# A change to a kernel

A Trainium2 kernel in raw Bass. Each change is traced through the code before it is run; then its result is given, and at the end why.

## The inputs

From the reference program:

~~~python
kernel_name = 'mk_prb_d1_jaxref_r8_989fe9'
_drawn_inputs = setup_inputs
def setup_inputs(seed: int=0):
    np.random.seed(seed)
    _w = jnp.asarray
    def _L0_attn_setup():
        import jax, jax.numpy as jnp
        import numpy as np
        H = 16
        TOPK_RATIO = 0.05
        LN_EPS = 1e-05
        def _layernorm(t, gamma, beta):
            mu = t.mean(-1, keepdims=True)
            var = t.var(-1, keepdims=True)
            return (t - mu) * jax.lax.rsqrt(var + LN_EPS) * gamma + beta
        key = jax.random.key(seed)
        ks = jax.random.split(key, 4)
        B, N, C = (2, 256, 128)
        x = jax.random.normal(ks[0], (B, N, C), dtype=jnp.float32)
        Wqkv = jax.random.normal(ks[1], (3 * C, C), dtype=jnp.float32) * (1.0 / np.sqrt(C))
        Wproj = jax.random.normal(ks[2], (C, C), dtype=jnp.float32) * (1.0 / np.sqrt(C))
        return {'x': x, 'Wqkv': Wqkv, 'bqkv': jnp.zeros((3 * C,), jnp.float32), 'q_gamma': jnp.ones((C // H,), jnp.float32), 'q_beta': jnp.zeros((C // H,), jnp.float32), 'k_gamma': jnp.ones((C // H,), jnp.float32), 'k_beta': jnp.zeros((C // H,), jnp.float32), 'alpha': jnp.full((H,), 0.5, jnp.float32), 'Wproj': Wproj, 'bproj': jnp.zeros((C,), jnp.float32)}
    _L0_attn_in = _L0_attn_setup()
    def _L0_ffn_setup():
        import jax, jax.numpy as jnp
        import numpy as np
        NUM_OPS, B, T, D = (8, 8, 64, 128)
        key = jax.random.key(seed)
        k1, k2, k3, k4 = jax.random.split(key, 4)
        x = jax.random.normal(k1, (B, T, D), dtype=jnp.float32)
        W = jax.random.normal(k2, (NUM_OPS, D, D), dtype=jnp.float32) * 0.02
        b = jnp.zeros((NUM_OPS, D), dtype=jnp.float32)
        logits = 0.001 * jax.random.normal(k3, (NUM_OPS,), dtype=jnp.float32)
        u = jax.random.uniform(k4, (NUM_OPS,), dtype=jnp.float32, minval=1e-06, maxval=1.0 - 1e-06)
        return {'x': x, 'W': W, 'b': b, 'logits': logits, 'u': u}
    _L0_ffn_in = _L0_ffn_setup()
    _d = {'L0_attn_x': _L0_attn_in['x'], 'L0_attn_Wqkv': _L0_attn_in['Wqkv'], 'L0_attn_bqkv': _L0_attn_in['bqkv'], 'L0_attn_q_gamma': _L0_attn_in['q_gamma'], 'L0_attn_q_beta': _L0_attn_in['q_beta'], 'L0_attn_k_gamma': _L0_attn_in['k_gamma'], 'L0_attn_k_beta': _L0_attn_in['k_beta'], 'L0_attn_alpha': _L0_attn_in['alpha'], 'L0_attn_Wproj': _L0_attn_in['Wproj'], 'L0_attn_bproj': _L0_attn_in['bproj'], 'L0_ffn_W': _L0_ffn_in['W'], 'L0_ffn_b': _L0_ffn_in['b'], 'L0_ffn_logits': _L0_ffn_in['logits'], 'L0_ffn_u': _L0_ffn_in['u']}
    _x0 = _d['L0_attn_x']
    _d['L0_attn_x'] = jax.random.normal(jax.random.fold_in(jax.random.key(seed), 1), (32, 256, 128), dtype=_x0.dtype)
    del _x0
    return _d
def setup_inputs(seed=0):
    import zlib
    import numpy as np
    out = dict(_drawn_inputs(seed))
    spreads = {'L0_attn_bqkv': (0.0, 0.1),
     'L0_attn_q_gamma': (1.0, 0.2),
     'L0_attn_q_beta': (0.0, 0.1),
     'L0_attn_k_gamma': (1.0, 0.2),
     'L0_attn_k_beta': (0.0, 0.8),
     'L0_attn_alpha': (0.5, 0.6),
     'L0_attn_bproj': (0.0, 0.1),
     'L0_ffn_b': (0.0, 0.1)}
    factors = {}
    for name, (base, spread) in spreads.items():
        noise = np.random.default_rng([zlib.crc32(name.encode()), seed]).standard_normal(out[name].shape)
        drawn = base * np.exp(spread * noise) if base else spread * noise
        out[name] = jnp.asarray(drawn.astype(out[name].dtype))
    for name, factor in factors.items():
        out[name] = (out[name] * factor).astype(out[name].dtype)
    return out
~~~

## The kernel

This version passes the check below. Parts that the changes do not touch are left out, as marked.

~~~python
from contextlib import ExitStack
import numpy as np
import concourse.bass as bass
from concourse import mybir
F32 = mybir.dt.float32
BF16 = mybir.dt.bfloat16
ALU = mybir.AluOpType
ACT = mybir.ActivationFunctionType
AX_X = mybir.AxisListType.X
P = 128
H = 16
D = 8
C = H * D
N = 256
NT = N // P
TOPK = max(1, int(N * 0.05))
LN_EPS = 1e-5
SUM_EPS = 1e-8
SHARE_MIN = 1e-20
Z_EPS = 1e-6
SIDE_SCALE = float(np.float32(D) ** -0.25)
UNITS = H // 2
TILES = 4
QUADS = H // 4
VW = 32
VA = D + 1
REMOVED = -1.0
HUGE = float(2 ** 40)
PARTS = 3
SLOTS = [(0, 0), (0, 1), (0, 2), (1, 0), (1, 1), (1, 2), (2, 0), (2, 1)]
SLOTS_OF = ((slice(0, 3), slice(3, 6), slice(6, 8)), (slice(0, 8, 3), slice(1, 8, 3), slice(2, 8, 3)))
ROWS = len(SLOTS) * D
POOL_TILES = (3, 3, 3, 3, 4, 3, 3, 3)
POOL_SUM = sum(POOL_TILES)
POOL_UPTO = tuple(sum(POOL_TILES[:v]) for v in range(UNITS + 1))
RING = 8
FIRST = 4
XRING = 4
STEPS = 5
GROUPS = 2 * NT * H
def wait(engine, semaphore, value):
    if isinstance(value, int) and value <= 0:
        return None
    return engine.wait_ge(semaphore, value)
def wait_alone(engine, semaphore, value, passed):
    w = wait(engine, semaphore, value)
    if w is not None:
        w.then_inc(passed, 1)
def build(nc, x, Wqkv, bqkv, q_gamma, q_beta, k_gamma, k_beta, alpha, Wproj, bproj, W, bW, logits, u, y):
    B = x.shape[0]
    OPS = W.shape[0]
    assert x.shape[1:] == (N, C) and 2 * ROWS == P
    for side in range(2):
        for p in range(PARTS):
            assert [parts[side] for parts in SLOTS[SLOTS_OF[side][p]]] == [p] * sum(parts[side] == p for parts in SLOTS)
    scratch = nc.dram_tensor("part_slots", (2, H * ROWS, N), BF16, kind="Internal").ap()
    x_t = x.rearrange("b (t p) c -> b p t c", p=P)
    y_t = y.rearrange("b (t p) c -> b p t c", p=P)
    def exists(batch):
        return not isinstance(batch, int) or 0 <= batch < B
    with ExitStack() as ctx:
        def sb(name, shape, dt=F32):
            return ctx.enter_context(nc.sbuf_tensor(name, shape, dt))
        def ps(name, shape, dt=F32):
            return ctx.enter_context(nc.psum_tensor(name, shape, dt))
        def sem(name):
            return ctx.enter_context(nc.semaphore(name))
        ident = sb("ident", [P, P])
        minus_huge = sb("minus_huge", [P, P], BF16)
        minus_one = sb("minus_one", [P, P], BF16)
# ... lines 71 to 95 left out
        gamma = sb("gamma", [P, 2, H, D])
        beta = sb("beta", [P, 2, H, D])
        mix = sb("mix", [P, 7, H])
        x_sb = sb("x_sb", [P, 2, NT, C])
        stats = sb("stats", [P, NT, 6])
        moments = sb("moments", [P, GROUPS + NT, 2])
        log = sb("log", [P, GROUPS + NT])
        rsqrt = sb("rsqrt", [P, 4, GROUPS + NT])
# ... lines 104 to 107 left out
        qk_raw = sb("qk_raw", [P, NT * 2 * C])
        sq_half = sb("sq_half", [P, NT * 2 * H, 4])
        sq_quarter = sb("sq_quarter", [P, NT * 2 * H, 2])
        qk_a = sb("qk_a", [P, NT * 2 * C])
        qk_b = sb("qk_b", [P, NT * 2 * C])
        qkn = sb("qkn", [P, NT * 2 * C])
        part = sb("part", [P, PARTS, 2, N], BF16)
# ... lines 115 to 147 left out
        score_ps = ps("score_ps", [P, 2, 2, NT, N])
        turn_ps = ps("turn_ps", [P, 2, NT, N])
        pv_ps = ps("pv_ps", [P, 512])
        work_ps = ps("work_ps", [P, 512])
        names = """wqk_loaded wvp_loaded bq_loaded gb_loaded gate_loaded ops_loaded even_x_loaded odd_x_loaded even_res_loaded odd_res_loaded y_stored
            pool_const pool_step gather_ready ident_ready setup_p setup_q gate_step
            wqk_copied w_vpT wvp_copied wqk_ready bqk_ready gb_ready gate_diff gate_logs mix_ready wv_ready bv_ready head_ready bout_ready
            scores_ready top_ready rest_ready next_ready drop_ready e8_ready waits_passed
            exp_done gap_step below_pool below_act turn_ready turn_copied pv_ready pv_copied below_dve half_ready half_copied
            x_stats x_mean rsqrt_step rsqrt_ready newton xn_ready
            w_xT xT_copied w_qk_ready sq_ready sq_step raw_ready ss_ready
            n_step qkn_ready w_qkT w_rest part_ready slots_written first_loaded slots_loaded
            dmax_ready dsub_ready dexp_ready ksum_step ksum_ready over_logs over_ready feat_ready
            w_v_ready v_copied w_kv kv_ready w_qfT qfT_copied w_lin lin_copied lin_ready
            w_turn sums_copied eps_ready osp_ready w_osT osT_copied w_out y_ready""".split()
        s = {n: sem(n) for n in names}
        x_loaded = (s["even_x_loaded"], s["odd_x_loaded"])
        res_loaded = (s["even_res_loaded"], s["odd_res_loaded"])
        block = ctx.enter_context(nc.Block())
        def slot_rows(side, p):
            return scratch[side].rearrange("(c s) n -> c s n", c=C)[:, SLOTS_OF[side][p]]
        def part_copies(side, p):
            n = len(range(len(SLOTS))[SLOTS_OF[side][p]])
            return part[:, p, side, :].unsqueeze(1).to_broadcast([P, n, N])
        def iterations(engine, body):
            for it in range(-2, B):
                body(it, it % 2, it % XRING)
        @block.sync
        def _(sp):
            sp.dma_start(x_sb[:, 0], x_t[0]).then_inc(x_loaded[0], 16)
            sp.dma_start(b_row[:, :], bqkv.partition_broadcast(PARTS)).then_inc(s["bq_loaded"], 16)
            sp.dma_start(mix[:, 0, :], alpha.partition_broadcast(P)).then_inc(s["gate_loaded"], 16)
            sp.dma_start(gate[:, 0, :], logits.partition_broadcast(P)).then_inc(s["gate_loaded"], 16)
            sp.dma_start(gate[:, 1, :], u.partition_broadcast(P)).then_inc(s["gate_loaded"], 16)
            sp.dma_start(w_in[:, 2, :], Wqkv[2 * P:3 * P]).then_inc(s["wvp_loaded"], 16)
            sp.dma_start(w_in[:, 3, :], Wproj).then_inc(s["wvp_loaded"], 16)
            sp.dma_start(x_sb[:, 1], x_t[1]).then_inc(x_loaded[1], 16)
            for i, (g_in, b_in) in enumerate(((q_gamma, q_beta), (k_gamma, k_beta))):
                sp.dma_start(gamma_in[:, i, :], g_in.partition_broadcast(P)).then_inc(s["gb_loaded"], 16)
                sp.dma_start(beta_in[:, i, :], b_in.partition_broadcast(P)).then_inc(s["gb_loaded"], 16)
            sp.dma_start(w_ops[:, :, :], W.rearrange("o d e -> d o e")).then_inc(s["ops_loaded"], 16)
            sp.dma_start(b_ops[:, :, :], bW.partition_broadcast(PARTS)).then_inc(s["ops_loaded"], 16)
            sp.dma_start(b_out[:, :], bproj.partition_broadcast(PARTS)).then_inc(s["ops_loaded"], 16)
            def store(it):
                if exists(it - 2):
                    wait_alone(sp, s["y_ready"], it - 1, s["waits_passed"])
                    sp.dma_start(y_t[it - 2], out_sb[:, it % 2]).then_inc(s["y_stored"], 16)
            def body(it, par, xr):
                nxt = 1 - par
                if exists(it + 3) and not (isinstance(it, int) and it < -1):
                    wait_alone(sp, s["xn_ready"], NT * (it + 2), s["waits_passed"])
                    sp.dma_start(x_sb[:, nxt], x_t[it + 3]).then_inc(x_loaded[nxt], 16)
                if exists(it + 1):
                    wait_alone(sp, s["first_loaded"], 32 * (it + 1), s["waits_passed"])
# ... lines 202 to 223 left out
            def select(out, op, fill, base_, pattern, mult, n):
                pool.wait_ge(s["pool_step"], n)
                return nc.gpsimd.affine_select(out=out, in_=out, compare_op=op, fill=fill, base=base_,
                                               pattern=pattern, channel_multiplier=mult)
# ... lines 228 to 253 left out
            def halves(ap):
                return ap.rearrange("p (t f) -> p t f", t=NT)
            def heads(ap):
                return ap.rearrange("p (g d) -> p g d", d=D)
            def spread(ap):
                return ap.unsqueeze(2).to_broadcast([P, NT * 2 * H, D])
            def refine(it):
                lo = 0 if exists(it + 1) else GROUPS
                hi = GROUPS + NT if exists(it + 2) else GROUPS
                n = STEPS * (it + 2)
                v, r, half, out = (rsqrt[:, i, lo:hi] for i in range(4))
                pool.wait_ge(s["rsqrt_ready"], 2 * (it + 3))
                nc.gpsimd.tensor_tensor(half, half, v, ALU.mult).then_inc(s["newton"], 1)
                wait_alone(pool, s["newton"], n + 1, s["waits_passed"])
                nc.gpsimd.tensor_scalar(half, half, -1.0, 1.5, ALU.mult, ALU.add).then_inc(s["newton"], 1)
                pool.wait_ge(s["newton"], n + 2)
                nc.gpsimd.tensor_tensor(out, r, half, ALU.mult).then_inc(s["newton"], 1)
            def shift(it):
                n = STEPS * (it + 2)
                pool.wait_ge(s["newton"], n + 3)
                nc.gpsimd.tensor_tensor(x_shift[:, 0], moments[:, GROUPS:, 0], rsqrt[:, 3, GROUPS:],
                                        ALU.mult).then_inc(s["newton"], 1)
                wait_alone(pool, s["newton"], n + 4, s["waits_passed"])
                nc.gpsimd.tensor_scalar(x_shift[:, 1], x_shift[:, 0], -1.0, None, ALU.mult).then_inc(s["newton"], 1)
# ... lines 278 to 291 left out
            def setup(ins):
                step[0] += 1
                ins.then_inc(s["setup_q"], 1)
                pool.wait_ge(s["setup_q"], step[0])
# ... lines 296 to 418 left out
        def _(dve):
            step = [0]
            def setup(ins):
                step[0] += 1
                ins.then_inc(s["setup_p"], 1)
                dve.wait_ge(s["setup_p"], step[0])
            def in_parts(row, cols):
# ... lines 426 to 435 left out
                return nc.vector.scalar_tensor_tensor(out=bias3[:, cols], in0=r2, scalar=own[2], in1=total,
                                                      op0=ALU.mult, op1=ALU.add)
            def newton(cols, n):
                v, r, half, out = (rsqrt[:, i, cols] for i in range(4))
                dve.wait_ge(s["rsqrt_ready"], 2 * (n // STEPS + 1))
                nc.vector.tensor_tensor(half, half, v, ALU.mult).then_inc(s["newton"], 1)
                alone(s["newton"], n + 1)
                nc.vector.tensor_scalar(half, half, -1.0, 1.5, ALU.mult, ALU.add).then_inc(s["newton"], 1)
                dve.wait_ge(s["newton"], n + 2)
                nc.vector.tensor_tensor(out, r, half, ALU.mult).then_inc(s["newton"], 1)
            def stage_weights():
                dve.wait_ge(s["bq_loaded"], 16)
# ... lines 448 to 460 left out
                nc.vector.scalar_tensor_tensor(out=x_shift[:, 1], in0=moments[:, GROUPS:, 0], scalar=-1.0,
                                               in1=rsqrt[:, 3, GROUPS:], op0=ALU.mult, op1=ALU.mult).then_inc(
                                                   s["newton"], 2)
                in_parts(b_row[:, 0:2 * C], slice(0, 2 * C)).then_inc(s["bqk_ready"], 1)
                dve.wait_ge(s["gate_loaded"], 16 * 3)
                setup(nc.vector.reduce_max(gate[:, 2, 0:1], gate[:, 0, :], AX_X))
                nc.vector.tensor_scalar(gate[:, 3, :], gate[:, 0, :], gate[:, 2, 0:1], None,
                                        ALU.subtract).then_inc(s["gate_diff"], 1)
                for i in range(OPS):
                    last = nc.vector.memset(gate[:, 4, i:i + 1], float(OPS - i))
                setup(last)
                alone(s["gate_logs"], 1)
                setup(nc.vector.tensor_scalar(mix[:, 1, :], mix[:, 1, :], 1.0, None, ALU.add))
                setup(nc.vector.reciprocal(mix[:, 2, :], mix[:, 1, :]))
                nc.vector.tensor_scalar(mix[:, 3, :], mix[:, 2, :], SHARE_MIN, None, ALU.max).then_inc(s["mix_ready"], 1)
                alone(s["mix_ready"], 1)
                setup(nc.vector.tensor_scalar(mix[:, 4, :], mix[:, 2, :], -1.0, 1.0, ALU.mult, ALU.add))
                setup(nc.vector.reciprocal(mix[:, 5, :], mix[:, 3, :]))
                setup(nc.vector.tensor_tensor(mix[:, 6, :], mix[:, 4, :], mix[:, 5, :], ALU.mult))
            def stage_squares():
                dve.wait_ge(s["sq_ready"], 1)
                nc.vector.tensor_reduce(moments[:, 0:GROUPS, 1], qk_sq[:].rearrange("p (g d) -> p g d", d=D), AX_X, ALU.add).then_inc(
                    s["ss_ready"], 1)
            def stage_normalise():
                newton(slice(0, GROUPS + NT), STEPS)
                def heads(ap):
                    return ap.rearrange("p (g d) -> p g d", d=D)
                def halves(ap):
                    return ap.rearrange("p (t f) -> p t f", t=NT)
                def spread(ap):
                    return ap.unsqueeze(2).to_broadcast([P, NT * 2 * H, D])
                dve.wait_ge(s["raw_ready"], 1)
                dve.wait_ge(s["newton"], STEPS + 3)
                nc.vector.tensor_tensor(heads(qk_a[:]), heads(qk_raw[:]), spread(rsqrt[:, 3, 0:GROUPS]), ALU.mult).then_inc(s["n_step"], 1)
                dve.wait_ge(s["gb_ready"], 4)
                dve.wait_ge(s["n_step"], 1)
                nc.vector.tensor_tensor(halves(qk_b[:]), halves(qk_a[:]), gamma[:].rearrange(
                    "p a h d -> p (a h d)").unsqueeze(1).to_broadcast([P, NT, 2 * C]), ALU.mult).then_inc(s["n_step"], 1)
                dve.wait_ge(s["n_step"], 2)
                nc.vector.tensor_tensor(halves(qkn[:]), halves(qk_b[:]), beta[:].rearrange(
                    "p a h d -> p (a h d)").unsqueeze(1).to_broadcast([P, NT, 2 * C]), ALU.add).then_inc(
                        s["qkn_ready"], 1)
                dve.wait_ge(s["qkn_ready"], 1)
                nc.vector.tensor_reduce(d_max[:], heads(qkn[:]), AX_X, ALU.max).then_inc(s["dmax_ready"], 1)
                dve.wait_ge(s["dmax_ready"], 1)
                nc.vector.tensor_tensor(heads(d_sub[:]), heads(qkn[:]), spread(d_max[:]), ALU.subtract).then_inc(
                    s["dsub_ready"], 1)
                dve.wait_ge(s["pool_const"], 7)
                nc.vector.tensor_tensor(own_head[:, :, 0:D], own_head[:, :, 0:D],
                                        mix[:, 6, :].unsqueeze(2).to_broadcast([P, H, D]),
                                        ALU.mult).then_inc(s["head_ready"], 1)
                dve.wait_ge(s["gate_logs"], 2)
                setup(nc.vector.tensor_scalar(gate[:, 3, :], gate[:, 3, :], gate[:, 5, 1:2], None, ALU.subtract))
                setup(nc.vector.tensor_tensor(gate[:, 3, :], gate[:, 3, :], gate[:, 6, :], ALU.subtract))
                setup(nc.vector.reduce_max(gate[:, 2, 1:2], gate[:, 3, :], AX_X))
                setup(nc.vector.scalar_tensor_tensor(out=gate[:, 7, :], in0=gate[:, 3, :], scalar=gate[:, 2, 1:2],
                                                     in1=gate[:, 4, :], op0=ALU.is_ge, op1=ALU.mult))
                setup(nc.vector.reduce_max(gate[:, 2, 2:3], gate[:, 7, :], AX_X))
                setup(nc.vector.tensor_scalar(gate[:, 8, :], gate[:, 7, :], gate[:, 2, 2:3], None, ALU.is_ge))
            def stage_select():
                dve.wait_ge(s["ops_loaded"], 16 * 3)
                for dst, src, n in ((w_sel, w_ops, P), (b_sel, b_ops, PARTS)):
                    setup(nc.vector.tensor_tensor(src[:], src[:], gate[0:n, 8, :].unsqueeze(2).to_broadcast([n, OPS, C]),
                                                  ALU.mult))
                    setup(nc.vector.tensor_tensor(src[:, 0:4], src[:, 0:4], src[:, 4:8], ALU.add))
                    setup(nc.vector.tensor_tensor(src[:, 0:2], src[:, 0:2], src[:, 2:4], ALU.add))
                    setup(nc.vector.tensor_tensor(dst[:], src[:, 0], src[:, 1], ALU.add))
            def stage_out_bias():
                setup(nc.vector.tensor_tensor(b_out[:], b_out[:], b_sel[:], ALU.add))
                in_parts(b_out[:], slice(3 * C, 4 * C)).then_inc(s["bout_ready"], 1)
            def alone(semaphore, value):
                wait_alone(dve, semaphore, value, s["waits_passed"])
            def body(it, par, xr):
                nxt = 1 - par
                def largest(g, q, t):
                    alone(s["scores_ready"], g + 1)
                    nc.vector.max(top[:, q, t, 1:9], score_ps[:, q, t // 2, t % 2, :]).then_inc(s["top_ready"], 1)
                def remove(u_, t):
                    g1 = it * UNITS + u_ - 1
                    wait(dve, s["next_ready"], TILES * (g1 - 1) + t + 1)
                    alone(s["e8_ready"], g1 + 1)
                    nc.vector.match_replace(rest[:, t, :], e8[:, (u_ - 1) % 2, t, :], e[:, (u_ - 1) % RING, t, :],
                                            REMOVED).then_inc(s["rest_ready"], 1)
                def following(u_, t):
                    alone(s["rest_ready"], TILES * (it * UNITS + u_ - 1) + t + 1)
                    nc.vector.max(next8[:, (u_ - 1) % RING, t, :], rest[:, t, :]).then_inc(s["next_ready"], 1)
                def extra(u_, k):
# ... lines 548 to 551 left out
                        nc.vector.tensor_tensor(kv[:], work_ps[:, 0:H * VA].rearrange("p (h e) -> p h e", e=VA),
                                                own_head[:], ALU.mult).then_inc(s["kv_ready"], 1)
                    if u_ == 3 and k == 5 and it >= 0 and exists(it + 1):
                        dve.wait_ge(s["qkn_ready"], it + 2)
                        nc.vector.tensor_reduce(d_max[:], qkn[:].rearrange("p (g d) -> p g d", d=D), AX_X,
                                                ALU.max).then_inc(s["dmax_ready"], 1)
                    if u_ == 0 and exists(it + 2):
                        if k == 2:
                            dve.wait_ge(x_loaded[par], 16 + 8 * (it + 2 - par))
                            for t in range(NT):
                                nc.vector.bn_stats(stats[:, t], x_sb[:, par, t]).then_inc(s["x_stats"], 1)
                        if k == 5:
                            alone(s["x_stats"], NT * (it + 3))
                            alone(s["newton"], STEPS * (it + 2))
                            for t in range(NT):
                                nc.vector.bn_aggr(moments[:, GROUPS + t], stats[:, t]).then_inc(s["x_mean"], 1)
                for u_ in range(UNITS):
                    if (it, u_) == (-2, 2):
# ... lines 570 to 607 left out
            def end_remove(t):
                u_, g1 = UNITS - 1, B * UNITS - 1
                dve.wait_ge(s["next_ready"], TILES * (g1 - 1) + t + 1)
                alone(s["e8_ready"], g1 + 1)
                nc.vector.match_replace(rest[:, t, :], e8[:, u_ % 2, t, :], e[:, u_, t, :],
                                        REMOVED).then_inc(s["rest_ready"], 1)
            def end_following(t):
                alone(s["rest_ready"], TILES * (B * UNITS - 1) + t + 1)
                nc.vector.max(next8[:, UNITS - 1, t, :], rest[:, t, :]).then_inc(s["next_ready"], 1)
# ... lines 617 to 644 left out
        def _(act):
# ... lines 646 to 651 left out
            def stage_gate():
                act.wait_ge(s["gate_diff"], 1)
                act.wait_ge(s["gate_loaded"], 16 * 3)
                nc.scalar.activation(gate[:, 9, :], gate[:, 3, :], ACT.Exp,
                                     accum_out=gate[:, 5, 0:1]).then_inc(s["gate_step"], 1)
                nc.scalar.activation(gate[:, 10, :], gate[:, 1, :], ACT.Ln).then_inc(s["gate_step"], 1)
                nc.scalar.activation(mix[:, 1, :], mix[:, 0, :], ACT.Exp, scale=-1.0).then_inc(s["gate_logs"], 1)
                act.wait_ge(s["gate_step"], 2)
                nc.scalar.activation(gate[:, 5, 1:2], gate[:, 5, 0:1], ACT.Ln)
                nc.scalar.activation(gate[:, 6, :], gate[:, 10, :], ACT.Ln, scale=-1.0).then_inc(s["gate_logs"], 1)
            def rsqrt_steps(it):
# ... lines 663 to 670 left out
                nc.scalar.activation(log[:, lo:hi], moments[:, lo:hi, 1], ACT.Ln, bias=LN_EPS).then_inc(
                    s["rsqrt_step"], 1)
                nc.scalar.activation(rsqrt[:, 0, lo:hi], moments[:, lo:hi, 1], ACT.Identity, bias=LN_EPS).then_inc(
                    s["rsqrt_ready"], 1)
                act.wait_ge(s["rsqrt_step"], 2 * n + 1)
                nc.scalar.activation(rsqrt[:, 1, lo:hi], log[:, lo:hi], ACT.Exp, scale=-0.5).then_inc(
                    s["rsqrt_step"], 1)
                act.wait_ge(s["rsqrt_step"], 2 * n + 2)
                nc.scalar.activation(rsqrt[:, 2, lo:hi], rsqrt[:, 1, lo:hi], ACT.Square,
                                     scale=float(0.5 ** 0.5)).then_inc(s["rsqrt_ready"], 1)
            def over_range(it):
                first = 0 if exists(it - 1) else 1 if exists(it) else 2
                last = 3 if exists(it + 1) else 2 if exists(it) else 1
                return first * NT * H, last * NT * H
            def body(it, par, xr):
                nxt = 1 - par
                for u_ in range(UNITS):
# ... lines 688 to 700 left out
                    if u_ == 1 and exists(it - 2):
                        act.wait_ge(s["w_osT"], it - 1)
                        nc.scalar.copy(osT[:], pv_ps[:, 0:N]).then_inc(s["osT_copied"], 1)
                    if u_ == 1 and (exists(it + 1) or exists(it + 2)):
                        rsqrt_steps(it)
                    if u_ == 3 and exists(it):
                        act.wait_ge(s["w_lin"], it + 1)
                        wait(act, s["lin_ready"], it)
                        nc.scalar.copy(lin_raw.rearrange("p g e -> p (g e)"), work_ps[:, 0:NT * H * VA]).then_inc(
                            s["lin_copied"], 1)
                    if u_ == 4 and exists(it + 1):
                        act.wait_ge(s["w_qkT"], it + 2)
                        wait(act, s["slots_written"], 16 * 2 * PARTS * (it + 1))
                        nc.scalar.copy(part[:, 0], work_ps[:].rearrange("p (a n) -> p a n", a=2)).then_inc(
                            s["part_ready"], 1)
                        if it == -1:
                            act.wait_ge(s["part_ready"], 1)
                            act.dma_start(slot_rows(1, 0), part_copies(1, 0)).then_inc(s["slots_written"], 16)
                    if u_ == 6 and exists(it + 1):
                        act.wait_ge(s["w_v_ready"], it + 2)
                        nc.scalar.copy(v_aug[:, nxt, :, :, 0:D].rearrange("p t h d -> p (t h) d"),
                                       (pv_ps if it == -1 else work_ps)[:, 0:NT * C].rearrange(
                                           "p (g d) -> p g d", d=D)).then_inc(s["v_copied"], 1)
                    if (it, u_) == (-1, 6):
                        act.wait_ge(s["w_xT"], it + 4)
                        nc.scalar.copy(xnT[:, (xr + 2) % XRING], work_ps[:, 0:N]).then_inc(s["xT_copied"], 1)
                    if exists(it):
                        act.wait_ge(s["drop_ready"], g + 1)
# ... lines 729 to 737 left out
                    if u_ in (0, 4) and exists(it - 1):
                        act.wait_ge(s["pv_ready"], it * QUADS + (u_ - 6) // 2 + 1)
                        if u_ == 0:
                            wait(act, s["w_turn"], it - 2)
                        nc.scalar.copy(oT[:, nxt, u_ // 4].rearrange("p a n -> p (a n)"), pv_ps[:]).then_inc(
                            s["pv_copied"], 1)
                    if u_ == 5 and exists(it - 1):
                        act.wait_ge(s["w_turn"], it)
                        wait(act, s["osp_ready"], it - 1)
                        nc.scalar.copy(sums_sb.rearrange("p g e -> p (g e)"), pv_ps[:, 0:NT * H * VA]).then_inc(
                            s["sums_copied"], 1)
                    if u_ == 0 and exists(it):
                        act.wait_ge(s["w_qfT"], it + 1)
                        wait(act, s["w_lin"], it)
                        nc.scalar.copy(qfT[:], work_ps[:, 0:N]).then_inc(s["qfT_copied"], 1)
                    if u_ in (4, 5) and exists(it + 1):
                        p = u_ - 3
                        act.wait_ge(s["w_rest"], 2 * (it + 1) + p)
                        nc.scalar.copy(part[:, p], work_ps[:].rearrange("p (a n) -> p a n", a=2)).then_inc(
                            s["part_ready"], 1)
                        if it == -1:
                            act.wait_ge(s["part_ready"], p + 1)
                            act.dma_start(slot_rows(1, p), part_copies(1, p)).then_inc(s["slots_written"], 16)
                    if u_ == (5 if it == -1 else 4) and exists(it + 1):
                        act.wait_ge(s["dsub_ready"], it + 2)
                        nc.scalar.activation(qk_exp[:, nxt].rearrange("p t a c -> p (t a c)"), d_sub[:], ACT.Exp,
                                             scale=1.0 / SIDE_SCALE).then_inc(s["dexp_ready"], 1)
                    if u_ == 3 and exists(it - 2):
                        act.wait_ge(s["w_out"], it - 1)
                        wait(act, s["y_stored"], 16 * (it - 3))
                        nc.scalar.copy(out_sb[:, par], pv_ps[:, 0:NT * C].rearrange("p (t c) -> p t c", t=NT)).then_inc(
                            s["y_ready"], 1)
                    if u_ == 5 and it == -2:
                        act.wait_ge(s["newton"], STEPS)
                        act.wait_ge(s["w_xT"], 1)
                        for t in range(NT):
# ... lines 774 to 785 left out
                    if u_ == 6 and exists(it + 2) and it != -1:
                        act.wait_ge(s["w_xT"], it + 4)
                        nc.scalar.copy(xnT[:, (xr + 2) % XRING], work_ps[:, 0:N]).then_inc(s["xT_copied"], 1)
                    if u_ == 7 and exists(it + 2):
                        act.wait_ge(s["w_qk_ready"], it + 3)
                        nc.scalar.activation(qk_sq[:], work_ps[:], ACT.Square,
                                             scale=float(D ** -0.5)).then_inc(s["sq_ready"], 1)
                        wait(act, s["n_step"], 2 * (it + 2))
                        nc.scalar.copy(qk_raw[:], work_ps[:]).then_inc(s["raw_ready"], 1)
                    if exists(it if u_ >= 2 else it - 1):
                        r = (u_ - 2) % RING
# ... lines 797 to 805 left out
            def end_kept(u_, dst, src):
                act.wait_ge(s["pv_ready"], B * QUADS + (u_ - 8) // 2 + 1)
                act.wait_ge(s["turn_ready"], B * UNITS + u_ - 3)
                nc.scalar.activation(dst, src, ACT.Relu).then_inc(s["turn_copied"], 1)
            def end_osT(batch, src):
                act.wait_ge(s["w_osT"], batch + 1)
                act.wait_ge(s["w_out"], batch)
                nc.scalar.copy(osT[:], src).then_inc(s["osT_copied"], 1)
            def end_y(batch):
                act.wait_ge(s["w_out"], batch + 1)
                act.wait_ge(s["y_stored"], 16 * (batch - 1))
                at = (batch - B + 2) * NT * C
                nc.scalar.copy(out_sb[:, batch % 2].rearrange("p t c -> p (t c)"), work_ps[:, at:at + NT * C]).then_inc(
                    s["y_ready"], 1)
# ... lines 820 to 839 left out
        def _(pe):
# ... lines 841 to 846 left out
            def body(it, par, xr):
# ... lines 848 to 898 left out
                def sums():
                    pe.wait_ge(s["pv_copied"], QUADS // 2 * it)
                    for t in range(NT):
                        for q in range(QUADS):
                            at = (t * QUADS + q) * 4 * VA
                            mm(pv_ps[:, at:at + P], oT[:, nxt, q // 2, 1 - q % 2, t * P:(t + 1) * P], gather[:],
                               start=(t == 0 and q == 0), stop=False, is_transpose=True, skip_group_check=True)
                    if it == 1:
                        pe.wait_ge(s["eps_ready"], 1)
                    mm(pv_ps[:, 0:NT * H * VA].rearrange("p (g e) -> p g e", e=VA)[:, :, D], eps_ident[:],
                       z[:, nxt].rearrange("p t h -> p (t h)"), start=False, stop=True,
                       skip_group_check=True).then_inc(s["w_turn"], 1)
                def remainder(p):
                    pe.wait_ge(s["part_ready"], PARTS * (it + 1) + p + 1)
                    mm(work_ps[:], minus_one[:], part[:, p].rearrange("p a n -> p (a n)"), start=False,
                       stop=True, skip_group_check=True).then_inc(s["w_rest"], 1)
                def early(u_):
                    if u_ == 0 and exists(it):
                        pe.wait_ge(s["dexp_ready"], it + 1)
                        if exists(it + 1):
                            pe.wait_ge(s["raw_ready"], it + 2)
                        else:
                            pe.wait_ge(s["v_copied"], it + 1)
                        for t in range(NT):
                            last = nc.tensor.transpose(work_ps[:, t * P:(t + 1) * P], qk_exp[:, par, t, 0, :], ident[:])
                        last.then_inc(s["w_qfT"], 1)
                    if u_ == 1 and exists(it - 2):
                        pe.wait_ge(s["osp_ready"], it - 1)
                        pe.wait_ge(s["lin_ready"], it - 1)
                        pe.wait_ge(s["pv_copied"], QUADS // 2 * it - 1 if exists(it - 1) else QUADS // 2 * B)
                        for t in range(NT):
                            dst = pv_ps[:, t * P:(t + 1) * P]
                            mm(dst, o_sparse[:, t, :], ident[:], start=True, stop=False, is_transpose=True)
                            last = mm(dst, lin[:, par, t, :], ident[:], start=False, stop=True, is_transpose=True)
                        last.then_inc(s["w_osT"], 1)
                    if u_ == 3 and exists(it - 2):
                        pe.wait_ge(s["osT_copied"], it - 1)
                        pe.wait_ge(s["bout_ready"], 1)
                        pe.wait_ge(res_loaded[par], 16 * ((it - 2) // 2 + 1))
                        for t in range(NT):
                            dst = pv_ps[:, t * C:(t + 1) * C]
                            mm(dst, ident[:], x_res[:, par, t, :], start=True, stop=False)
                            mm(dst, xnT[:, (xr - 2) % XRING, t * P:(t + 1) * P], w_sel[:], start=False, stop=False)
                            mm(dst, ones3[:], bias3[:, 3 * C:4 * C], start=False, stop=False)
                            last = mm(dst, osT[:, t * P:(t + 1) * P], w_proj[:], start=False, stop=True)
                        last.then_inc(s["w_out"], 1)
                    if u_ == 5 and exists(it + 1):
                        remainder(1)
                    if u_ == 6 and exists(it + 1) and it >= 0:
                        pe.wait_ge(s["part_ready"], PARTS * (it + 2))
                        for t in range(NT):
                            dst = work_ps[:, t * C:(t + 1) * C]
                            mm(dst, xnT[:, (xr + 1) % XRING, t * P:(t + 1) * P], w_v[:], start=True, stop=False)
                            last = mm(dst, ones3[:], bias3[:, 2 * C:3 * C], start=False, stop=True)
                        last.then_inc(s["w_v_ready"], 1)
                    if u_ == 7 and exists(it + 2):
                        pe.wait_ge(s["xT_copied"], it + 4)
                        if it == -2:
                            pe.wait_ge(s["wqk_ready"], 1)
                            pe.wait_ge(s["pool_const"], 7)
                            pe.wait_ge(s["gather_ready"], 4)
                        for t in range(NT):
                            dst = work_ps[:, t * 2 * C:(t + 1) * 2 * C]
                            mm(dst, xnT[:, (xr + 2) % XRING, t * P:(t + 1) * P], w_qk[:], start=True, stop=False)
                            if it == -2 and t == 0:
                                pe.wait_ge(s["bqk_ready"], 1)
                            last = mm(dst, ones3[:], bias3[:, 0:2 * C], start=False, stop=True)
                        last.then_inc(s["w_qk_ready"], 1)
                def first_values():
                    pe.wait_ge(s["wv_ready"], 1)
                    pe.wait_ge(s["wvp_copied"], 1)
                    for t in range(NT):
                        mm(pv_ps[:, t * C:(t + 1) * C], xnT[:, 0, t * P:(t + 1) * P], w_v[:], start=(t == 0),
                           stop=False, skip_group_check=True)
                def first_value_bias():
                    pe.wait_ge(s["bv_ready"], 1)
                    for t in range(NT):
                        last = mm(pv_ps[:, t * C:(t + 1) * C], ones3[:], bias3[:, 2 * C:3 * C], start=False, stop=True,
                                  skip_group_check=True)
                    last.then_inc(s["w_v_ready"], 1)
                def late(u_):
# ... lines 980 to 993 left out
                        last.then_inc(s["w_lin"], 1)
                    if u_ == 3 and exists(it + 1):
                        if it == -1:
                            first_values()
                        wait(pe, s["lin_copied"], it + 1)
                        pe.wait_ge(s["qkn_ready"], it + 2)
                        for side in range(2):
                            for t in range(NT):
                                first = side == 0 and t == 0
                                last = mm(work_ps[:, side * N + t * P:side * N + (t + 1) * P],
                                          qkn[:, (2 * t + side) * C:(2 * t + side + 1) * C], ident[:],
                                          start=first, stop=side == 1 and t == NT - 1, is_transpose=True)
                        last.then_inc(s["w_qkT"], 1)
                    if (it, u_) == (-1, 3):
                        first_value_bias()
                    if u_ == 4 and exists(it + 1):
                        remainder(0)
                    if (it, u_) == (B - 1, 5):
                        pe.wait_ge(s["lin_copied"], B)
# ... lines 1013 to 1020 left out
                                   skip_group_check=True)
                                mm(dst, ones3[:], bias3[:, 3 * C:4 * C], start=False, stop=False, skip_group_check=True)
                    if u_ == 6 and exists(it + 2):
                        pe.wait_ge(s["xn_ready"], NT * (it + 3))
                        if it == -1:
                            pe.wait_ge(s["part_ready"], PARTS)
                        else:
                            wait(pe, s["v_copied"], it + 2)
                        wait(pe, s["xT_copied"], it + 3)
                        for t in range(NT):
                            last = nc.tensor.transpose(work_ps[:, t * P:(t + 1) * P], xn[:, t, :], ident[:])
                        last.then_inc(s["w_xT"], 1)
                def other_weights():
                    pe.wait_ge(s["wvp_loaded"], 16 * 2)
                    for i in range(2):
                        last = nc.tensor.transpose(pv_ps[:, i * P:(i + 1) * P], w_in[:, 2 + i, :], ident[:])
                    last.then_inc(s["w_vpT"], 1)
# ... lines 1038 to 1052 left out
            def end_tile(r, t, dst):
                for mc in range(NT):
                    keys = slice(mc * P, (mc + 1) * P)
                    out = dst[:, t // 2, mc, (t % 2) * P:(t % 2 + 1) * P]
                    mm(out, e[:, r, t, keys], ident[:], start=True, stop=False, is_transpose=True)
                    last = mm(out, below[:, r, t, keys], minus_huge[:], start=False, stop=True)
                return last
            def end_product(q, dst, heads):
                for mc in range(NT):
                    for j in heads:
                        last = mm(dst[32 * j:32 * (j + 1), :], v_aug[:, side, mc, 4 * q + j, :],
                                  kept[:, (2 * q + j // 2) % 4, j % 2, mc, :], start=(mc == 0), stop=(mc == NT - 1),
                                  tile_position=(0, 32 * j))
                return last
            def end_turned(dst, rows, first):
                for t in range(NT):
                    last = mm(dst[:, t * P:(t + 1) * P], rows[:, t, :], ident[:], start=(first and t == 0), stop=not first,
                              is_transpose=True, skip_group_check=True)
                return last
            def end_out(batch):
                pe.wait_ge(s["osT_copied"], batch + 1)
                for t in range(NT):
                    at = (batch - B + 2) * NT * C + t * C
                    last = mm(work_ps[:, at:at + C], osT[:, t * P:(t + 1) * P], w_proj[:], start=False, stop=True,
                              skip_group_check=True)
                last.then_inc(s["w_out"], 1)
# ... lines 1079 to 1139 left out
_NAMES = ["L0_attn_x", "L0_attn_Wqkv", "L0_attn_bqkv", "L0_attn_q_gamma", "L0_attn_q_beta", "L0_attn_k_gamma",
          "L0_attn_k_beta", "L0_attn_alpha", "L0_attn_Wproj", "L0_attn_bproj", "L0_ffn_W", "L0_ffn_b",
          "L0_ffn_logits", "L0_ffn_u"]
def kernel(**inputs):
# ... lines 1144 to 1147 left out
    for name in _NAMES:
        a = np.ascontiguousarray(inputs[name])
        arrays[f"in_{name}"] = a
        args.append(nc.dram_tensor(f"in_{name}", a.shape, mybir.dt.from_np(a.dtype), kind="ExternalInput").ap())
    shape = arrays["in_L0_attn_x"].shape
    args.append(nc.dram_tensor("out_y", shape, F32, kind="ExternalOutput").ap())
# ... lines 1154 to 1157 left out
~~~

## The check

Each version is built for the chip and then run in the instruction-level simulator with its race detector on. The run must end, and the outputs must be finite and agree with the reference within bounds. A version can fail by a data race, a semaphore race, a deadlock, NaN or inf, wrong values, a read of memory that it has not written, or a refusal by the build. The simulator fills memory that was never written with NaN and refuses most reads of bytes that still belong to an earlier tile.

## Change 1, to the kernel above

~~~diff
--- before.py
+++ after.py
@@ -156,7 +156,7 @@
             exp_done gap_step below_pool below_act turn_ready turn_copied pv_ready pv_copied below_dve half_ready half_copied
             x_stats x_mean rsqrt_step rsqrt_ready newton xn_ready
             w_xT xT_copied w_qk_ready sq_ready sq_step raw_ready ss_ready
-            n_step qkn_ready w_qkT w_rest part_ready slots_written first_loaded slots_loaded
+            n_step qkn_ready w_qkT w_rest key_part part_ready slots_written first_loaded slots_loaded
             dmax_ready dsub_ready dexp_ready ksum_step ksum_ready over_logs over_ready feat_ready
             w_v_ready v_copied w_kv kv_ready w_qfT qfT_copied w_lin lin_copied lin_ready
             w_turn sums_copied eps_ready osp_ready w_osT osT_copied w_out y_ready""".split()
@@ -469,6 +469,13 @@
                 for i in range(OPS):
                     last = nc.vector.memset(gate[:, 4, i:i + 1], float(OPS - i))
                 setup(last)
+                dve.wait_ge(x_loaded[1], 16)
+                for t in range(NT):
+                    nc.vector.bn_stats(stats[:, t], x_sb[:, 1, t]).then_inc(s["x_stats"], 1)
+                alone(s["x_stats"], NT * 2)
+                alone(s["newton"], STEPS)
+                for t in range(NT):
+                    nc.vector.bn_aggr(moments[:, GROUPS + t], stats[:, t]).then_inc(s["x_mean"], 1)
                 alone(s["gate_logs"], 1)
                 setup(nc.vector.tensor_scalar(mix[:, 1, :], mix[:, 1, :], 1.0, None, ALU.add))
                 setup(nc.vector.reciprocal(mix[:, 2, :], mix[:, 1, :]))
@@ -482,7 +489,6 @@
                 nc.vector.tensor_reduce(moments[:, 0:GROUPS, 1], qk_sq[:].rearrange("p (g d) -> p g d", d=D), AX_X, ALU.add).then_inc(
                     s["ss_ready"], 1)
             def stage_normalise():
-                newton(slice(0, GROUPS + NT), STEPS)
                 def heads(ap):
                     return ap.rearrange("p (g d) -> p g d", d=D)
                 def halves(ap):
@@ -490,21 +496,28 @@
                 def spread(ap):
                     return ap.unsqueeze(2).to_broadcast([P, NT * 2 * H, D])
                 dve.wait_ge(s["raw_ready"], 1)
+                dve.wait_ge(s["gb_ready"], 4)
+                nc.vector.tensor_tensor(halves(qk_a[:]), halves(qk_raw[:]), gamma[:].rearrange(
+                    "p a h d -> p (a h d)").unsqueeze(1).to_broadcast([P, NT, 2 * C]), ALU.mult).then_inc(s["n_step"], 1)
+                newton(slice(0, GROUPS + NT), STEPS)
                 dve.wait_ge(s["newton"], STEPS + 3)
-                nc.vector.tensor_tensor(heads(qk_a[:]), heads(qk_raw[:]), spread(rsqrt[:, 3, 0:GROUPS]), ALU.mult).then_inc(s["n_step"], 1)
-                dve.wait_ge(s["gb_ready"], 4)
                 dve.wait_ge(s["n_step"], 1)
-                nc.vector.tensor_tensor(halves(qk_b[:]), halves(qk_a[:]), gamma[:].rearrange(
-                    "p a h d -> p (a h d)").unsqueeze(1).to_broadcast([P, NT, 2 * C]), ALU.mult).then_inc(s["n_step"], 1)
+                nc.vector.tensor_tensor(heads(qk_b[:]), heads(qk_a[:]), spread(rsqrt[:, 3, 0:GROUPS]), ALU.mult).then_inc(
+                    s["n_step"], 1)
                 dve.wait_ge(s["n_step"], 2)
                 nc.vector.tensor_tensor(halves(qkn[:]), halves(qk_b[:]), beta[:].rearrange(
                     "p a h d -> p (a h d)").unsqueeze(1).to_broadcast([P, NT, 2 * C]), ALU.add).then_inc(
                         s["qkn_ready"], 1)
                 dve.wait_ge(s["qkn_ready"], 1)
                 nc.vector.tensor_reduce(d_max[:], heads(qkn[:]), AX_X, ALU.max).then_inc(s["dmax_ready"], 1)
+                dve.wait_ge(s["w_qkT"], 1)
+                nc.vector.tensor_copy(part[:, 0, 1, :], work_ps[:, N:2 * N]).then_inc(s["key_part"], 1)
                 dve.wait_ge(s["dmax_ready"], 1)
                 nc.vector.tensor_tensor(heads(d_sub[:]), heads(qkn[:]), spread(d_max[:]), ALU.subtract).then_inc(
                     s["dsub_ready"], 1)
+                for p in range(1, PARTS):
+                    dve.wait_ge(s["w_rest"], p)
+                    nc.vector.tensor_copy(part[:, p, 1, :], work_ps[:, N:2 * N]).then_inc(s["key_part"], 1)
                 dve.wait_ge(s["pool_const"], 7)
                 nc.vector.tensor_tensor(own_head[:, :, 0:D], own_head[:, :, 0:D],
                                         mix[:, 6, :].unsqueeze(2).to_broadcast([P, H, D]),
@@ -555,7 +568,7 @@
                         dve.wait_ge(s["qkn_ready"], it + 2)
                         nc.vector.tensor_reduce(d_max[:], qkn[:].rearrange("p (g d) -> p g d", d=D), AX_X,
                                                 ALU.max).then_inc(s["dmax_ready"], 1)
-                    if u_ == 0 and exists(it + 2):
+                    if u_ == 0 and exists(it + 2) and it != -1:
                         if k == 2:
                             dve.wait_ge(x_loaded[par], 16 + 8 * (it + 2 - par))
                             for t in range(NT):
@@ -711,10 +724,11 @@
                     if u_ == 4 and exists(it + 1):
                         act.wait_ge(s["w_qkT"], it + 2)
                         wait(act, s["slots_written"], 16 * 2 * PARTS * (it + 1))
-                        nc.scalar.copy(part[:, 0], work_ps[:].rearrange("p (a n) -> p a n", a=2)).then_inc(
-                            s["part_ready"], 1)
+                        sides = 1 if it == -1 else 2
+                        nc.scalar.copy(part[:, 0, 0:sides], work_ps[:, 0:sides * N].rearrange(
+                            "p (a n) -> p a n", a=sides)).then_inc(s["part_ready"], 1)
                         if it == -1:
-                            act.wait_ge(s["part_ready"], 1)
+                            act.wait_ge(s["key_part"], 1)
                             act.dma_start(slot_rows(1, 0), part_copies(1, 0)).then_inc(s["slots_written"], 16)
                     if u_ == 6 and exists(it + 1):
                         act.wait_ge(s["w_v_ready"], it + 2)
@@ -753,10 +767,11 @@
                     if u_ in (4, 5) and exists(it + 1):
                         p = u_ - 3
                         act.wait_ge(s["w_rest"], 2 * (it + 1) + p)
-                        nc.scalar.copy(part[:, p], work_ps[:].rearrange("p (a n) -> p a n", a=2)).then_inc(
-                            s["part_ready"], 1)
+                        sides = 1 if it == -1 else 2
+                        nc.scalar.copy(part[:, p, 0:sides], work_ps[:, 0:sides * N].rearrange(
+                            "p (a n) -> p a n", a=sides)).then_inc(s["part_ready"], 1)
                         if it == -1:
-                            act.wait_ge(s["part_ready"], p + 1)
+                            act.wait_ge(s["key_part"], p + 1)
                             act.dma_start(slot_rows(1, p), part_copies(1, p)).then_inc(s["slots_written"], 16)
                     if u_ == (5 if it == -1 else 4) and exists(it + 1):
                         act.wait_ge(s["dsub_ready"], it + 2)
@@ -910,6 +925,8 @@
                        skip_group_check=True).then_inc(s["w_turn"], 1)
                 def remainder(p):
                     pe.wait_ge(s["part_ready"], PARTS * (it + 1) + p + 1)
+                    if it == -1:
+                        pe.wait_ge(s["key_part"], p + 1)
                     mm(work_ps[:], minus_one[:], part[:, p].rearrange("p a n -> p (a n)"), start=False,
                        stop=True, skip_group_check=True).then_inc(s["w_rest"], 1)
                 def early(u_):
@@ -1024,6 +1041,7 @@
                         pe.wait_ge(s["xn_ready"], NT * (it + 3))
                         if it == -1:
                             pe.wait_ge(s["part_ready"], PARTS)
+                            pe.wait_ge(s["key_part"], PARTS)
                         else:
                             wait(pe, s["v_copied"], it + 2)
                         wait(pe, s["xT_copied"], it + 3)
~~~

### Trace

1. Hunks in order.
 - Names: a new semaphore `key_part`.
 - DVE setup after the `gate[:, 4, ...]` memsets: batch 1's `bn_stats` and `bn_aggr`, touching `x_sb[:, 1]`, `stats`, `moments[:, GROUPS:]`, `x_stats`, `x_mean`.
 - `stage_normalise`: gamma is applied before the inverse root, and `newton` moves later.
 - `stage_normalise` also gains DVE copies of `work_ps[:, N:2 * N]` into `part[:, p, 1, :]`.
 - `extra`: statistics are skipped at it = -1.
 - ACT, u_ 4 and 5: at it = -1 only side 0 is copied. The DMA of side 1 waits on `key_part`.
 - PE `remainder` and the u_ 6 transpose gain `key_part` waits at it = -1.

2. Do the moved statistics keep their counts? Trip it = -2 leaves `x_stats` at 2. The new pair brings it to 4, and `alone(s["x_stats"], NT * 2)` asks for 4. Trip it = 0 asks for `NT * 3` = 6 after its own two, with it = -1 skipped. `x_mean` follows the same count. The load wait `16` equals the removed trip's 16 + 8*(1-1). Counts hold.

3. Can the new `bn_aggr` overwrite moments still in use? ACT's Ln and Identity at it = -2 read `moments[:, lo:hi, 1]`. `newton` waits for `rsqrt_ready` 2, the later Square on ACT, whose input chain follows the Ln; Identity supplies the other increment. `x_shift` also reads the moments, on DVE, and its `.then_inc(s["newton"], 2)` brings newton to 5. `alone(s["newton"], STEPS)` waits for exactly that. `stats` is rewritten only after the earlier aggregation fed those roots. Ordered by newton = 5; the exact `x_mean` wait inside `rsqrt_steps` is left out.

4. Is the reordered normalisation right? qk_raw * gamma goes to `qk_a`, and n_step becomes 1. `qk_b` = `qk_a` * r after newton reaches 8 and n_step 1, giving n_step 2. `qkn` = `qk_b` + beta follows n_step 2. Algebraically this is the same product with a different rounding. ACT overwrites `qk_raw` at it = -1, u_ 7 after `n_step` 2, which covers the read of qk_raw. The views and shapes are unchanged: [P, NT, 2C] for gamma and [P, 64, 8] for the root.

5. Does the new startup exchange form a cycle?
 - PE's late(3) waits `qkn_ready` 1 and raises `w_qkT` to 1.
 - DVE waits `w_qkT` 1, copies p = 0, key_part = 1, then raises dsub_ready to 1.
 - ACT waits `w_qkT` 1 and copies side 0, part_ready = 1. It waits key_part 1 for its DMA.
 - `remainder(0)` needs part_ready 1 and key_part 1, and gives w_rest 1.
 - ACT and DVE copy p = 1, giving counts of 2. `remainder(1)` needs both, and gives w_rest 2.
 - Both copy p = 2, giving 3. PE's u_ 6 needs 3 of each.
 - ACT's dexp at u_ 5 needs dsub_ready 1, which DVE raised before waiting w_rest.
 
 On these lines there is no cycle. Before `remainder(0)`, PE also waits `bv_ready`, and before the transposes `wv_ready`; the producers of both are left out, so no deadlock is inferred.

6. Who writes `part` before each reader? Side 0 at it = -1 is written by ACT, with `sides` = 1 and a source `work_ps[:, 0:256]`. Side 1 is written by DVE from columns 256 to 512. The key DMA waits `key_part` p + 1, and `remainder(p)` waits both semaphores. ACT's full-width copy at it = 0 waits `slots_written` 96, which includes the DMAs of side 1. The query-side DMA is in left-out lines and is assumed nowhere here. Side 1 is written in time.

7. Are the new operands legal? DVE takes one fp32 PSUM input and writes bf16 in SBUF, [P, 256] to [P, 256], at an element-aligned start. ACT's one-sided view [P, 1, 256] matches its source. The narrow-write rule concerns PSUM destinations, and `part` is SBUF. Legal.

8. What orders the two PSUM reads? `work_ps = ps("work_ps", [P, 512])` holds 512 * 4 = 2048 bytes per partition, exactly one bank. At p = 0 the gates are
 `act.wait_ge(s["w_qkT"], it + 2)` with it = -1, hence 1, and
 `dve.wait_ge(s["w_qkT"], 1)`.
 Both are met by the same transpose increment. ACT then reads columns 0 to 255, and DVE reads columns 256 to 511, on all 128 partitions. ACT waits for `key_part` only after its copy, for the DMA. DVE never waits for `part_ready`.

9. Could a neighbouring instruction separate them by accident? DVE first issues the `d_max` reduction, which needs only `qkn_ready`; ACT's remaining work before u_ 4 is unrelated. A timing gap would not be an ordering edge. At p = 1 the gates are `act.wait_ge(s["w_rest"], 1)` and `dve.wait_ge(s["w_rest"], 1)`. ACT has nothing visible between, and DVE at most d_sub. At p = 2 both wait `w_rest` 2, and each engine can be parked there, ready to start on the same increment. Nothing orders the pair at any of the three trips.

10. Do disjoint columns make it harmless? The Trainium skill's page on PSUM, Partial Sum Buffer, says that two different engines in one bank and quadrant collide even at disjoint columns, and that a ScalarE read with a VectorE read was among the measured pairs; the hardware reports an error, and colliding readers get wrong data. Both copies cover all four quadrants of the one bank. Byte overlap is therefore not the test: this is an unordered bank conflict. Before the change, one ACT instruction read both halves, so the pair is new.

11. Is PE's later write into that bank safe? `remainder` waits part_ready and key_part for the same p, and the u_ 6 transpose waits three of each. Accumulation onto bytes still being read is excluded. `first_values` writes `pv_ps`, a separate 2 KiB bank. Only the read pair stays open.

12. Semaphore uniqueness: `key_part` is raised only by DVE, three times, and its copies are spaced by `w_rest` waits that themselves need the previous `key_part`. A wait for 1, 2 or 3 has only one possible source.

13. Weighing: the counts, values and visible exchange hold. The fault that stands is the ACT and DVE pair in `work_ps`, open on every run at p = 0, 1 and 2, and all but simultaneous at p = 2. It leaves no byte overlap, so a check that looks only at bytes would let it by, which keeps a pass quite possible. By the stated rule on banks, the forecast is a PSUM bank conflict between the two engines' copies.

Verdict before the run: it fails with a data race (chance of passing: 45 in 100).

### Result

The version failed with a data race.

~~~text
PsumBankConflict: PSUM bank conflict (core 0): Activation READ(work_ps) and the earlier DVE READ(work_ps) both use PSUM bank 7, partitions 0-31, and nothing orders them: the earlier instruction is DVE instruction #50 and engine Activation is only synchronized with DVE instructions through #48.
Prior Instruction I-5105 : DVE TensorCopy wait:S[w_qkT]>=1 out=[dt.bfloat16@part_set+256:[[1536, 128], [1, 256]]] in=[dt.float32@work_ps_set+256:[[512, 128], [1, 256]]]  update:S[key_part]++1
Current Instruction I-12975 : ACT TensorCopy wait:S[w_qkT]>=1 out=[dt.bfloat16@part_set:[[1536, 128], [1, 256]]] in=[dt.float32@work_ps_set:[[512, 128], [1, 256]]]  update:S[part_ready]++1
~~~

## Trying a fix

Steps 8 to 10 found this fault. The ACT copy I-12975 and the DVE copy I-5105 both read bank 7 through `work_ps` after `w_qkT` 1; ACT is synchronized through DVE #48, while the copy is #50. One repair is to order the reads at p = 0, 1 and 2, so ACT takes `key_part` p + 1 first.

~~~diff
--- before.py
+++ after.py
@@ -725,4 +725,6 @@
                         act.wait_ge(s["w_qkT"], it + 2)
                         wait(act, s["slots_written"], 16 * 2 * PARTS * (it + 1))
+                        if it == -1:
+                            act.wait_ge(s["key_part"], 1)
                         sides = 1 if it == -1 else 2
                         nc.scalar.copy(part[:, 0, 0:sides], work_ps[:, 0:sides * N].rearrange(
@@ -768,4 +770,6 @@
                         p = u_ - 3
                         act.wait_ge(s["w_rest"], 2 * (it + 1) + p)
+                        if it == -1:
+                            act.wait_ge(s["key_part"], p + 1)
                         sides = 1 if it == -1 else 2
                         nc.scalar.copy(part[:, p, 0:sides], work_ps[:, 0:sides * N].rearrange(
~~~

Each ACT copy at it = -1 now follows the DVE copy of the same p, so all three read pairs are ordered. DVE's copy p needs only `w_qkT` 1 or `w_rest` p, which rests on `part_ready` p, not p + 1, so no cycle arises. No count changes, and the DMA waits stay. What remains is a second fault hidden behind the first, perhaps around the moved statistics and left-out waits. A pass is likely. Chance of passing: 88 in 100.

The patched version passed the check.

The run confirms that the ordered copies pass the check; the patched version was not run on a chip. It is a cure: both engines keep their halves, but the overlap of the two reads at it = -1 is given up. By the same rule a DVE wait for `part_ready` p + 1 before its copy of p would order the pair the other way; that was not run, and whether it could close a cycle rests in part on left-out lines. No run tested the second hunk alone. The forecast's "needs only" is too narrow: DVE also passes earlier waits, such as `dve.wait_ge(s["dmax_ready"], 1)` ahead of p = 1.

## Why change 1 failed

The deciding rule, which the PSUM page of the Trainium skill and the check share: two engines may not use one bank and quadrant unordered, reads and disjoint columns included. Before the change one ACT instruction read both halves, so this pair of reads did not exist.

On a chip the skill page gives `PSUM_COLLISION` and wrong data for readers that overlap in time; here the two start from one increment, so harm is likely. Not run on a chip.

The trace in hindsight. The forecast of the failure was right. Step 8 decided it, and step 10 supplied the rule. Step 3 holds: the `.then_inc(s["newton"], 2)` on `x_shift` brings newton to 5 on top of the three increments printed inside `newton`, whose first call is in left-out lines. Step 9 has one false claim, "ACT has nothing visible between": the changed code shows `act.wait_ge(s["key_part"], 1)` and an `act.dma_start` between ACT's copies for p = 0 and p = 1. That wait is met by DVE's copy for p = 0, so it does not order the pair at p = 1, and the step's conclusion stands. Step 5 left the unseen producers of `bv_ready` and `wv_ready` open, and step 3 the left-out first lines of `rsqrt_steps`; the patched version ran to its end and passed with both as they were. The first result settles step 13's doubt whether the check goes by bytes: it goes by bank and partitions.

To carry over. When a PSUM evacuation is split between ScalarE and VectorE, check for an ordering edge between the two reads by bank and quadrant; disjoint columns behind one shared semaphore do not separate them.
